# A change to a kernel

A Trainium2 kernel in raw Bass. Each change is traced through the code before it is run; then its result is given, and at the end why.

## The inputs

From the reference program:

~~~python
kernel_name = 'mk_gps_d1_gnn_r8_b4d0e2'
~~~

The reference program's inputs, by name, type and shape:

~~~text
x: float32 [1250, 1024]
src: int32 [20000]
dst: int32 [20000]
L0_gnn_W_self0: float32 [1024, 1024]
L0_gnn_W_neigh0: float32 [1024, 1024]
L0_gnn_b0: float32 [1024]
L0_gnn_W_self1: float32 [1024, 1024]
L0_gnn_W_neigh1: float32 [1024, 1024]
L0_gnn_b1: float32 [1024]
L0_mix_w_qkv: float32 [1024, 3072]
L0_mix_w_out: float32 [1024, 1024]
L0_mix_b_out: float32 [1024]
L0_mix_proj: float32 [16, 64, 256]
L0_ffn_w1: float32 [512, 1024]
L0_ffn_conv_w: float32 [512, 1, 3]
L0_ffn_conv_b: float32 [512]
L0_ffn_w2: float32 [1024, 512]
~~~

## The kernel

This version passes the check below. Parts that the changes do not touch are left out, as marked.

~~~python
from contextlib import ExitStack
import concourse.bass as bass
from concourse import mybir
F32 = mybir.dt.float32
F32R = mybir.dt.float32r
BF16 = mybir.dt.bfloat16
I32 = mybir.dt.int32
ALU = mybir.AluOpType
ACT = mybir.ActivationFunctionType
AX_X = mybir.AxisListType.X
ds = bass.ds
N, D, E = 1250, 1024, 20000
P = 128
M = 125
NT = N // M
M_EVEN = 112
KC = D // P
CT = 3
CW = 418
WIDTH = (CW, CW, N - 2 * CW)
BANK = 512
EPS_LN = 1e-5
W = 25
NW = N // W
GROUPS = ((0, 15), (15, 35), (35, NW))
WC = NT * W
EC = 4
# ... lines 28 to 34 left out
PW = 256
HID = 512
HC = HID // P
EPS_Q = 1e-5
PAIRS = NT // 2
# ... lines 40 to 47 left out
class Space:
    def __init__(self, nc, tag, at):
        self.nc, self.tag, self.at, self.place = nc, tag, at, {}
    def sb(self, name, shape, dt):
        size = 2 if dt == BF16 else 4
        for n in shape[1:]:
            size *= n
        self.place[name] = self.at
        self.at += (size + 31) // 32 * 32
        assert self.at <= SBUF_END, (self.tag, name, self.at - SBUF_END)
        return self.nc.alloc_sbuf_tensor_at(f"{self.tag}_{name}", shape, dt, offset=self.place[name])
    def over(self, name, other, shape, dt):
        return self.nc.alloc_sbuf_tensor_at(f"{self.tag}_{name}", shape, dt, offset=self.place[other])
# ... lines 61 to 71 stand in the diff
        return self.psum(name, [P, BANK])
    def sem(self, name):
        self.sems.append(self.nc.alloc_semaphore(name=f"{self.tag}_{name}"))
        return self.sems[-1]
    def hand_over(self, sems):
        self.sems = [s for s in self.sems if not any(s is h for h in sems)]
        return sems
    def take(self, sems):
        self.sems.extend(sems)
        return sems
def spread_dma(engine, to, what, sem):
    engine.dma_start(to[0:M_EVEN], what[0:M_EVEN]).then_inc(sem, 16)
    engine.dma_start(to[M_EVEN:M], what[M_EVEN:M]).then_inc(sem, 16)
def panel(w, j, width=P):
    return w[:, ds(j * width, width)].rearrange("(c p) n -> p c n", p=P)
def tile(t):
    return slice(t * M, (t + 1) * M)
def cols(t, off=0):
    return slice(t * CW + off, t * CW + off + WIDTH[t])
# ... lines 91 to 95 left out
        last = pe.matmul(out, ll, rh, start=False, stop=final)
    return last
def stage_nodes(nc, space, x, edges_dram, w_v, w_next, ident, ident_b, ones_r, xT_hi, xT_lo, adj, x_all, wide, v_dram):
# ... lines 99 to 101 left out
    with ExitStack() as stack:
        m = Pool(nc, stack, "nodes")
        wide_hi, wide_lo, wide_raw = wide
# ... lines 105 to 107 left out
        v_kept_at = space.sb("v_st", [P, 2, BANK], F32)
# ... lines 109 to 126 left out
        edges = space.sb("edges", [P, 2, NW, EC], I32)
# ... lines 128 to 159 left out
        turned_hi = m.sem("turned_hi")
        turned_lo = m.sem("turned_lo")
# ... lines 162 to 167 stand in the diff
        counted = m.sem("counted")
# ... lines 169 to 183 left out
        block = stack.enter_context(nc.Block())
        HALF = 2 * PW
        UNITS = 3 * NT
        WV = ((wide_hi[:, :, :], wide_lo[:, :, :], wide_raw[:, :, :]),
# ... lines 188 to 190 left out
        def unit(u):
            if u < NT:
                return u, slice(0, HALF), 0
            q, t = divmod(u - NT, NT)
            return t, slice(HALF + q * PW, HALF + (q + 1) * PW), 1 + q
# ... lines 196 to 204 left out
        def _(sp):
            def load_x(i):
                a, b = LOADS[i]
                spread_dma(sp, x_all[:, a:b, :], x[a * M:b * M, :].rearrange("(t p) d -> p t d", p=M), x_loaded[i])
            def load_windows(i, a, b):
                with sp.Fori(a, b) as j:
                    first = sp.value_load(start_i[0:1, ds(j, 1)], min_val=0, max_val=E)
                    sp.dma_start(edges[:, :, ds(j, 1), :].rearrange("p i a c -> p i (a c)"),
                                 edges_dram[:, ds(first, ECAP)].rearrange("i (p c) -> p i c", c=EC)
                                 ).then_inc(edges_in[i], 16)
            sp.dma_start(dst_i[0:M, :], rows(edges_dram[0, 0:E])).then_inc(dst_in, 16)
            with nc.allow_non_contiguous_dma(reason="one word of each row"):
                sp.dma_start(next_i[0:M - 1, :], rows(edges_dram[0, 0:E])[1:M, 0:1]).then_inc(next_in, 16)
            load_x(0)
            for i in range(FIRST):
                k = first_weights(i)
                sp.dma_start(wide_raw[:, k, :], panel(w_v, 0, HALF)[:, k, :]).then_inc(wv_first_in[i], 16)
                if i == 0:
                    load_x(1)
            for i in range(2, len(LOADS)):
                load_x(i)
            sp.dma_start(quart_raw[:, :, :], panel(w_v, 2, PW)).then_inc(wv_in[1], 16)
            sp.wait_ge(flag_set, 1)
            for i, (a, b) in enumerate(GROUPS):
# ... lines 229 to 234 stand in the diff
                      allow_small_or_imprecise_dtypes=True).then_inc(const_ready, 1)
            pool.memset(ident[:, :], 0.0).then_inc(const_ready, 1)
            pool.wait_ge(const_ready, 2)
            pool.affine_select(out=ident[:, :], in_=ident[:, :], compare_op=ALU.not_equal, fill=1.0,
                               base=0, pattern=[[-1, P]], channel_multiplier=1).then_inc(const_ready, 1)
            pool.wait_ge(const_ready, 3)
            pool.tensor_copy(ident_b[:, :], ident[:, :]).then_inc(const_ready, 1)
            pool.iota(iota_b[:, :], [[1, P]], base=0, channel_multiplier=0,
                      allow_small_or_imprecise_dtypes=True).then_inc(iota_ready, 1)
            pool.iota(iota_c[:, :], [[1, WC]], base=0, channel_multiplier=0,
                      allow_small_or_imprecise_dtypes=True).then_inc(iota_ready, 1)
            for i in range(1, FIRST):
                k = first_weights(i)
# ... lines 248 to 254 stand in the diff
                if u == NT - 1:
                    pool.wait_ge(v_done, NT)
                    for i, (at, w) in ((2, (slice(0, PW), panel(w_v, 3, PW))),
                                       (3, (slice(PW, HALF), panel(w_next, 0, PW)))):
                        pool.dma_start(wide_raw[:, :, at], w).then_inc(wv_in[i], 16)
        @block.vector
        def _(dve):
# ... lines 262 to 309 left out
            def split_w(i):
                hi, lo, raw = WV[i]
                dve.wait_ge(wv_hi_ready, FIRST + i)
                nc.vector.tensor_tensor(lo, raw, hi.bitcast(F32), ALU.subtract).then_inc(wv_ready, 1)
# ... lines 314 to 449 left out
            def split_w(i):
                hi, _, raw = WV[i]
                act.wait_ge(wv_in[i], 16)
                nc.scalar.copy(hi, raw).then_inc(wv_hi_ready, 1)
# ... lines 454 to 544 left out
        def _(pe):
# ... lines 546 to 605 left out
            with pe.If(every > 0):
                pe.wait_ge(window_kept, NW)
                pe.sem_inc(all_kept, 2)
                with pe.Fori(0, NW // 2) as q:
                    for i in range(2):
# ... lines 611 to 614 left out
                            group(i, base + g * (2 * GC), False, False)
# ... lines 616 to 623 stand in the diff
        wide_hi, wide_lo, wide_raw = wide
        wn_hi, wn_lo, wn_raw = (t[:, :, PW:2 * PW] for t in wide)
        ws_hi, ws_lo, ws_raw = ([t[:, :, s * P:(s + 1) * P] for s in range(2)] for t in wide)
        p_hi = space.sb("p_hi", [P, NT, PW], F32R)
        p_lo = space.sb("p_lo", [P, NT, PW], F32R)
        inv_row = space.sb("inv_row", [P, N], F32)
        b_col = space.sb("b_col", [P, KC], F32)
        mean = space.sb("mean", [P, 2, CW], F32)
        h_hi = space.sb("h_hi", [P, CT, CW], F32R)
# ... lines 633 to 639 stand in the diff
        scale = space.sb("scale", [P, 2], F32)
        ps_p = [m.bank(f"ps_p{i}") for i in range(2)]
        ps_s = [m.bank(f"ps_s{t}") for t in range(CT)]
        ps_n = [m.bank(f"ps_n{t}") for t in range(CT)]
        bias_in = m.sem("bias_in")
# ... lines 645 to 656 left out
        p_done = m.sem("p_done")
# ... lines 658 to 660 left out
        agg_done = m.sem("agg_done")
        mean_ready = m.sem("mean_ready")
        pre_ready = m.sem("pre_ready")
        h_hi_ready = m.sem("h_hi_ready")
# ... lines 665 to 670 stand in the diff
        total_summed = m.sem("total_summed")
# ... lines 672 to 677 left out
        block = stack.enter_context(nc.Block())
        NF_PAN, NCH = D // P, D // PW
        PIECES = [(ffn_w1T[2 * i * P:2 * (i + 1) * P, :], w1T_dram[:, 2 * i:2 * i + 2, :], HID, 0) for i in range(4)]
        PIECES += [(ffn_w2T[i * P:(i + 1) * P, :], w2T_dram[:, i:i + 1, :], D, 1) for i in range(4)]
        @block.sync
        def _(sp):
# ... lines 684 to 698 left out
            for f in range(NF_PAN):
# ... lines 700 to 708 left out
                sp.wait_ge(f_seen, 2 * f + 1)
                load_f(2 * f + 1)
                if f >= 4:
                    store_f(2 * f - 7)
# ... lines 713 to 727 stand in the diff
                act.wait_ge(ws_in[f % 2], 16 * (f // 2 + 1))
                nc.scalar.copy(ws_hi[f % 2], ws_raw[f % 2]).then_inc(ws_hi_ready, 1)
            def keep_p(n):
                act.wait_ge(p_done, n + 1)
# ... lines 732 to 752 left out
            for f in range(NF_PAN):
                if f % 2 == 0:
                    for n in range(f // 2 * NT, (f // 2 + 1) * NT):
# ... lines 756 to 761 stand in the diff
                    act.wait_ge(pre_ready, f * CT + t + 1)
                    if f:
                        act.wait_ge(h_out[t], 32 * f)
                    nc.scalar.activation(h_hi[:, t, 0:WIDTH[t]], pre[:, t, 0:WIDTH[t]], ACT.Relu).then_inc(h_hi_ready, 1)
# ... lines 766 to 771 left out
        def _(dve):
# ... lines 773 to 785 left out
            def sum_totals():
                dve.wait_ge(f_seen, 8)
                nc.vector.tensor_reduce(total[:, :], totals[:, :, :], AX_X, ALU.add).then_inc(total_ready, 1)
            def step():
# ... lines 790 to 795 stand in the diff
                if f == 4:
# ... lines 797 to 802 left out
                if f == 0:
# ... lines 804 to 807 left out
                    for t in range(CT):
                        dve.wait_ge(clamped, t + 1)
                        nc.vector.reciprocal(inv_row[:, cols(t)], inv_row[:, cols(t)]).then_inc(inv_ready, 1)
                    dve.wait_ge(inv_ready, CT)
# ... lines 812 to 836 stand in the diff
                    dve.wait_ge(wn_hi_ready, f // 2 + 1)
                    nc.vector.tensor_tensor(wn_lo, wn_raw, wn_hi.bitcast(F32), ALU.subtract).then_inc(wn_ready, 1)
# ... lines 839 to 842 left out
        def _(pe):
# ... lines 844 to 869 left out
            for f in range(NF_PAN):
# ... lines 871 to 888 left out
                for t in range(CT):
# ... lines 890 to 893 left out
                    for a in range(NT):
                        at = slice(f % 2 * P, (f % 2 + 1) * P)
                        pe.matmul(ps_n[t][:, 0:WIDTH[t]], p_hi[0:M, a, at], adj[0:M, a, cols(t)],
                                  start=(a == 0), stop=False)
                        last = pe.matmul(ps_n[t][:, 0:WIDTH[t]], p_lo[0:M, a, at], adj[0:M, a, cols(t)],
                                         start=False, stop=(a == NT - 1))
# ... lines 900 to 906 stand in the diff
PAIR = 2 * M
# ... lines 908 to 929 stand in the diff
        qf_hi = space.sb("qf_hi", [P, 2, 4, PAIR], F32R)
        qf_lo = space.sb("qf_lo", [P, 2, 4, PAIR], F32R)
        kvT = space.sb("kvT", [VW, 2 * NF], F32)
# ... lines 933 to 942 stand in the diff
        ps_kv = m.psum("ps_kv", [P, BANK])
# ... lines 944 to 951 stand in the diff
        wn_ready = m.sem("wn_ready")
        p_done = m.sem("p_done")
        p_hi_ready = m.sem("p_hi_ready")
        p_ready = m.sem("p_ready")
        w_hi_ready = {n: m.sem(f"w{n}_hi_ready") for n in "qk"}
        w_ready = {n: m.sem(f"w{n}_ready") for n in "qk"}
        pj_hi_ready = m.sem("pj_hi_ready")
        pj_ready = m.sem("pj_ready")
        g_done = {n: m.sem(f"{n}_done") for n in "qk"}
        t_hi_ready = {n: m.sem(f"{n}T_hi_ready") for n in "qk"}
        t_ready = {n: m.sem(f"{n}T_ready") for n in "qk"}
        z_done = m.sem("z_done")
# ... lines 964 to 968 left out
        kv_added = m.sem("kv_added")
# ... lines 970 to 979 left out
        o_kept = m.sem("o_kept")
# ... lines 981 to 984 left out
        att_out = m.sem("att_out")
        blank = m.sem("blank")
        next_in = m.sem("next_in")
        block = stack.enter_context(nc.Block())
# ... lines 989 to 994 left out
        def _(sp):
# ... lines 996 to 1001 left out
            def store(hp, s):
                sp.wait_ge(att_split, hp * STEPS + (s + 2))
                sp.dma_start(oT_hi_dram[ds(hp * P, P), s * PAIR:(s + 1) * PAIR], att_hi[:, :].bitcast(F32)).then_inc(att_out, 16)
                sp.dma_start(oT_lo_dram[ds(hp * P, P), s * PAIR:(s + 1) * PAIR], att_lo[:, :].bitcast(F32)).then_inc(att_out, 16)
            def load_v(hp):
                sp.dma_start(raw_v[0:M, :, :, :], v_dram[:, ds(hp * P, P)].rearrange("(t p) (h d) -> p t h d", p=M, h=2)
# ... lines 1008 to 1015 stand in the diff
            for hp in range(HP):
                if hp + 1 < HP:
                    sp.wait_ge(w_ready["q"], hp + 1)
# ... lines 1019 to 1029 left out
                if hp == HP - 1:
                    for c in range(CT):
                        sp.wait_ge(h_out[c], 32 * KC)
                    for c in range(CT):
                        sp.wait_ge(g_done["q"], hp * CT + (c + 1))
                        for part, dram in ((xT_hi, hT_hi_dram), (xT_lo, hT_lo_dram)):
                            sp.dma_start(part[:, :, cols(c)].bitcast(F32), panel(dram[:, cols(c)], 0, WIDTH[c])).then_inc(h_in[c], 16)
                for s in (0, 1):
                    store(hp, s)
            for s in (2, 3, 4):
# ... lines 1040 to 1046 stand in the diff
                pool.wait_ge(raw_in[n], hp * 16 + (16 if n == "q" else 0))
                nc.gpsimd.tensor_copy(w_hi[n][:, :, :], raw[n][:, :, :]).then_inc(w_hi_ready[n], 1)
            def split_att(hp, s):
                n = hp * STEPS + s
# ... lines 1051 to 1067 left out
            def split_k(hp, t):
# ... lines 1069 to 1073 left out
                else:
                    pool.wait_ge(k_odd_ready, hp * STEPS + (t // 2 + 1))
                nc.gpsimd.tensor_tensor(k_lo[0:M, t % 2, :], feat[0:M, t % 2, :], k_hi[0:M, t % 2, :].bitcast(F32),
                                        ALU.subtract).then_inc(k_ready, 1)
# ... lines 1078 to 1083 stand in the diff
            split_w("k", 1)
            for hp in range(HP):
                for s in range(STEPS):
# ... lines 1087 to 1094 left out
                if hp == HP - 1:
                    pool.wait_ge(next_in, 16)
# ... lines 1097 to 1107 stand in the diff
                    pool.wait_ge(g_done["k"], hp * CT + 2 * CT)
                    split_w("k", hp + 2)
# ... lines 1110 to 1112 left out
        def _(act):
# ... lines 1114 to 1169 left out
            def pair(hp, last=False):
# ... lines 1171 to 1184 left out
                for s in range(STEPS):
# ... lines 1186 to 1196 left out
                    if not last:
                        if s == STEPS - 1:
                            act.wait_ge(z_done, hp * (2 * NT) + 2 * NT)
# ... lines 1200 to 1208 stand in the diff
            for hp in range(HP):
                pair(hp, last=hp == HP - 1)
# ... lines 1211 to 1221 left out
        @block.vector
# ... lines 1223 to 1230 stand in the diff
                    dve.wait_ge(t_hi_ready[n], hp * (2 * CT) + (2 * t + h + 1))
                    nc.vector.tensor_tensor(headT[n][h][HALVES[1 - h], cols(t)], ps_g[BANKS[n][t][0]][r, 0:WIDTH[t]],
                                            headT[n][h][r, cols(t)].bitcast(F32), ALU.subtract).then_inc(t_ready[n], 1)
# ... lines 1234 to 1298 left out
            def keep_p(t):
                dve.wait_ge(p_hi_ready, t + 1)
                nc.vector.tensor_tensor(p_parts[t][1], ps_g[t % 2][0:M, 0:PW], p_parts[t][0].bitcast(F32),
                                        ALU.subtract).then_inc(p_ready, 1)
# ... lines 1303 to 1310 stand in the diff
            split_w("k", 1)
            for hp in range(HP):
                pair(hp, last=hp == HP - 1)
# ... lines 1314 to 1318 left out
            invert(HP - 1, 4)
            for t in range(1, FILL):
                keep_p(t)
# ... lines 1322 to 1327 stand in the diff
                    if u == 0:
                        pe.wait_ge(w_ready[n], hp + 1)
# ... lines 1330 to 1338 stand in the diff
                pe.wait_ge(feat_ready, hp * (2 * NT) + (i + 1))
# ... lines 1340 to 1426 left out
            pe.sem_inc(feat_ready, 2)
# ... lines 1428 to 1434 stand in the diff
            turn_q(HP - 1, NT - 2)
            turn_q(HP - 1, NT - 1)
            multiply(HP - 1, 3)
# ... lines 1438 to 1440 left out
            for t in range(FILL):
                pe.wait_ge(h_in[((t + 1) * M - 1) // CW], 32)
                if t >= 2:
                    pe.wait_ge(p_ready, t - 1)
# ... lines 1445 to 1453 stand in the diff
        mid = space.sb("mid", [P, 2, PW], F32)
        bias2 = space.over("bias2", "mean", [P, D], F32)
        bias = space.sb("bias", [P, D], F32)
        x_in = space.sb("x_in", [P, 2, PW], F32)
# ... lines 1458 to 1464 stand in the diff
        p_done = m.sem("p_done")
        p_hi_ready = m.sem("p_hi_ready")
        p_ready = m.sem("p_ready")
        agg_done = m.sem("agg_done")
        self_done = m.sem("self_done")
        mean_ready = m.sem("mean_ready")
        mid_ready = m.sem("mid_ready")
        mid_out = [m.sem(f"mid_out{i}") for i in range(2)]
        bias_in = m.sem("bias_in")
        bias_ready = m.sem("bias_ready")
# ... lines 1475 to 1481 left out
        block = stack.enter_context(nc.Block())
# ... lines 1483 to 1488 stand in the diff
        def _(sp):
            def load_w(n, j):
                sp.dma_start(raw[n][:, :, :], panel(w_neigh if n == "n" else w_self, j, PW)).then_inc(raw_in[n], 16)
# ... lines 1492 to 1503 left out
            def load_next(j):
                for n in "ns":
                    sp.wait_ge(w_ready[n], j + 1)
# ... lines 1507 to 1512 stand in the diff
                    sp.dma_start(out_raw[1][:, :, :], panel(w_out, 1, PW)).then_inc(out_in[1], 16)
# ... lines 1514 to 1535 left out
            sp.wait_ge(o_in, 64)
# ... lines 1537 to 1544 stand in the diff
                act.wait_ge(raw_in[n], j * 16 + 16)
                nc.scalar.copy(w_hi[n][:, :, :], raw[n][:, :, :]).then_inc(w_hi_ready[n], 1)
# ... lines 1547 to 1577 left out
            def split_w(n, j):
                dve.wait_ge(w_hi_ready[n], j + 1)
                nc.vector.tensor_tensor(w_lo[n][:, :, :], raw[n][:, :, :], w_hi[n][:, :, :].bitcast(F32),
                                        ALU.subtract).then_inc(w_ready[n], 1)
# ... lines 1582 to 1620 left out
        def _(pe):
# ... lines 1622 to 1624 left out
            def step(j, first=0):
# ... lines 1626 to 1630 left out
                for t in range(NT):
# ... lines 1632 to 1642 left out
                    last.then_inc(agg_done, 1)
            pe.sem_inc(p_done, FILL)
# ... lines 1645 to 1660 stand in the diff
        h = codes.sb("h", [P, HC, N + 2], F32)
        raw3 = codes.over("raw3", "h", [P, KC, PW], F32)
        qT = between.sb("qT", [P, KC, 2, PAIR], BF16)
# ... lines 1664 to 1676 left out
        unit = rest.sb("unit", [P, NT, 4], F32)
# ... lines 1678 to 1680 left out
        ps_s = m.bank("ps_s")
# ... lines 1682 to 1684 left out
        raw_in = m.sem("raw_in")
        w_hi_ready = m.sem("w_hi_ready")
        w_ready = m.sem("w_ready")
# ... lines 1688 to 1703 left out
        h_ready = m.sem("h_ready")
# ... lines 1705 to 1719 left out
        blank = m.sem("blank")
        chain = m.sem("chain")
        block = stack.enter_context(nc.Block())
        OWN, ALONE = 5, NT - 2
        UNITS = [(0, 0), (1, 0), (0, 1), (1, 1)] + [(t, i) for t in range(2, NT) for i in range(2)]
        place = {unit: n for n, unit in enumerate(UNITS)}
# ... lines 1726 to 1734 left out
        def _(sp):
            def load_o(t):
                for i, dram in enumerate((oT_hi_dram, oT_lo_dram)):
                    sp.dma_start(o[t % 2][:, i, :, :].bitcast(F32), dram[:, tile(t)].rearrange("(c p) n -> p c n", p=P)
                                 ).then_inc(o_in[t % 2], 16)
            def load_mid(t):
                spread_dma(sp, x1[:, t, :], mid_dram[tile(t), :], m_in[t])
            for i in range(2):
                sp.wait_ge(mid_out[i], 16 * (D // PW * NT // 2 + 1))
            for t in range(3):
                load_mid(t)
            for t in range(2, NT):
                sp.wait_ge(x_done, place[t - 2, 1] + 1)
                load_o(t)
                if t + 1 < NT:
                    load_mid(t + 1)
            for u in range(OWN, NT):
                sp.wait_ge(res_ready, u + 1)
                if u < ALONE:
                    sp.wait_ge(added, u + 1)
                spread_dma(sp, out[tile(u), :], x1[:, u, :], res_out[1])
            sp.wait_ge(res_out[0], 32 * OWN)
            sp.wait_ge(res_out[1], 32 * (NT - OWN))
        @block.gpsimd
        def _(pool):
            pool.dma_start(raw3[:, :, :], panel(w_out, 3, PW)).then_inc(raw_in, 16)
            pool.wait_ge(raw_in, 16)
            pool.dma_start(w1T[:, :, :], w1T_dram).then_inc(f_in, 16)
            pool.dma_start(w2T[:, :, :], w2T_dram).then_inc(f_in, 16)
# ... lines 1764 to 1769 stand in the diff
                                        ALU.add).then_inc(added, 1)
                if u < OWN:
                    pool.wait_ge(added, u + 1)
                    pool.wait_ge(res_ready, u + 1)
                    spread_dma(pool, out[tile(u), :], x1[:, u, :], res_out[0])
        @block.tensor
        def _(pe):
# ... lines 1777 to 1901 left out
            def split_w(i, raw):
                nc.scalar.copy(w_parts[1][:, i - 2, 0, :, :], raw).then_inc(w_hi_ready, 1)
# ... lines 1904 to 2027 left out
            def split_w(n):
                dve.wait_ge(w_hi_ready, n + 1)
                nc.vector.tensor_tensor(w_parts[1][:, n, 1, :, :], (out_raw2, raw3)[n][:, :, :],
                                        w_parts[1][:, n, 0, :, :].bitcast(F32),
                                        ALU.subtract).then_inc(w_ready, 1)
# ... lines 2033 to 2169 left out
def program(nc, x, edges, W_self0, W_neigh0, b0, W_self1, W_neigh1, b1, w_qkv, w_out, b_out, proj,
# ... lines 2171 to 2173 left out
    adj_dram, v_dram = dram("adj_dram", (M, NT, N)), dram("v", (N, D))
    hT_hi, hT_lo = dram("hT_hi", (D, N)), dram("hT_lo", (D, N))
    oT_hi, oT_lo = dram("oT_hi", (D, N)), dram("oT_lo", (D, N))
    mid = dram("mid", (N, D))
    w1T_dram, w2T_dram = dram("w1T", (P, KC, HID), BF16), dram("w2T", (P, HC, D), BF16)
    small = Space(nc, "all", SBUF_FIRST)
    ident = small.sb("ident", [P, P], F32)
    ident_b = small.sb("ident_b", [P, P], BF16)
    ones_r = small.sb("ones_r", [P, P], F32R)
    unit_w = small.sb("unit_w", [P, 2], F32)
    inv_col = small.sb("inv_col", [P, NT], F32)
    turned = Space(nc, "turned", small.at)
    xT_hi = turned.sb("hi", [P, KC, N], F32R)
    xT_lo = turned.sb("lo", [P, KC, N], F32R)
    graph = Space(nc, "graph", turned.at)
    adj = graph.sb("adj", [P, NT, N], F32R)
# ... lines 2190 to 2199 stand in the diff
    late = Space(nc, "late", later.at)
    w1_hi, w1_lo = {"n": late.sb("wn_hi", [P, KC, PW], F32R)}, {"n": late.sb("wn_lo", [P, KC, PW], F32R)}
    adj1 = late.sb("adj", [P, PAIRS, NT, 2 * M], F32R)
    p_at = SBUF_END - 8 * NT * PW
# ... lines 2204 to 2212 stand in the diff
    panel_size = 4 * PW * KC
    freed = Space(nc, "freed", late.place["wn_hi"])
    out_parts = [freed.sb("out_first", [P, 2, 2, KC, PW], F32R)]
    out_raw2 = freed.sb("out_raw2", [P, KC, PW], F32)
    o_kept = [freed.sb("o_even", [P, 2, KC, M], F32R), later.over("o_odd", "next_raw", [P, 2, KC, M], F32R)]
# ... lines 2218 to 2227 stand in the diff
          "L0_gnn_b1", "L0_mix_w_qkv", "L0_mix_w_out", "L0_mix_b_out", "L0_mix_proj", "L0_ffn_w1", "L0_ffn_conv_w",
# ... lines 2229 to 2247 left out
~~~

## The check

Each version is built for the chip and then run in the instruction-level simulator with its race detector on. The run must end, and the outputs must be finite and agree with the reference within bounds. A version can fail by a data race, a semaphore race, a deadlock, NaN or inf, wrong values, a read of memory that it has not written, or a refusal by the build. The simulator fills memory that was never written with NaN and refuses most reads of bytes that still belong to an earlier tile.

## Change 1, to the kernel above

~~~diff
--- before.py
+++ after.py
@@ -61,11 +61,11 @@
 class Pool:
     def __init__(self, nc, stack, tag):
         self.nc, self.stack, self.tag, self.sems = nc, stack, tag, []
-        stack.callback(self.close)
+    def clear(self):
+        self.nc.clear_and_free_semaphores(self.sems)
     def close(self):
-        if self.sems:
-            self.nc.clear_and_free_semaphores(self.sems)
-            self.nc.all_engine_barrier()
+        self.clear()
+        self.nc.all_engine_barrier()
     def psum(self, name, shape, dt=F32):
         return self.stack.enter_context(self.nc.psum_tensor(f"{self.tag}_{name}", shape, dt))
     def bank(self, name):
@@ -162,6 +162,7 @@
         v_done = m.sem("v_done")
         v_kept = m.sem("v_kept")
         v_out = [m.sem(f"v_out{i}") for i in range(2)]
+        v_last_out = m.sem("v_last_out")
         dst_in = m.sem("dst_in")
         src_in = m.sem("src_in")
         next_in = m.sem("next_in")
@@ -229,6 +230,9 @@
                 load_windows(i, a, b)
             sp.dma_start(src_i[0:M, :], rows(edges_dram[1, 0:E])).then_inc(src_in, 16)
             sp.wait_ge(src_in, 16)
+            t, at, _ = unit(UNITS - 1)
+            sp.wait_ge(v_kept, UNITS)
+            sp.dma_start(v_dram[tile(t), at], v_kept_at[0:M, (UNITS - 1) % 2, 0:at.stop - at.start]).then_inc(v_last_out, 16)
         @block.gpsimd
         def _(pool):
             pool.iota(limit[:, :], [[W, NW + 1]], base=0, channel_multiplier=0,
@@ -248,7 +252,7 @@
                 pool.wait_ge(wv_hi_ready, i + 1)
                 nc.gpsimd.tensor_tensor(wide_lo[:, k, :], wide_raw[:, k, :], wide_hi[:, k, :].bitcast(F32),
                                         ALU.subtract).then_inc(wv_rest_ready, 1)
-            for u in range(UNITS):
+            for u in range(UNITS - 1):
                 t, at, _ = unit(u)
                 pool.wait_ge(v_kept, u + 1)
                 pool.dma_start(v_dram[tile(t), at], v_kept_at[0:M, u % 2, 0:at.stop - at.start]).then_inc(v_out[u % 2], 16)
@@ -616,8 +620,8 @@
                         group(i, base + (ER - 2 * GC), False, True)
                         pe.wait_ge(all_hot_used, base + (ER + 2 * GC))
                         pe.sem_inc(all_done, 1)
-        return m.hand_over(v_out)
-def stage_sage0(nc, space, w_neigh, w_self, bias, ffn_w1T, ffn_w2T, xT_hi, xT_lo, adj, adj_dram, wide, inv_col,
+        return m, m.hand_over([*v_out, v_last_out])
+def stage_sage0(nc, space, before, w_neigh, w_self, bias, ffn_w1T, ffn_w2T, xT_hi, xT_lo, adj, adj_dram, wide, inv_col,
                 ident, ones_r, unit_w, hT_hi_dram, hT_lo_dram, w1T_dram, w2T_dram, w_next):
     with ExitStack() as stack:
         m = Pool(nc, stack, "sage0")
@@ -633,7 +637,7 @@
         h_lo = space.sb("h_lo", [P, CT, CW], F32R)
         pre = space.over("pre", "h_lo", [P, CT, CW], F32)
         raw_f = space.sb("raw_f", [P, D], F32)
-        next_raw = space.over("next_raw", "raw_f", [P, KC, P], F32)
+        next_hi, next_lo, next_raw = (t[:, :, PW:PW + P] for t in wide)
         tern = space.sb("tern", [P, D], BF16)
         totals = space.sb("totals", [P, 2, 4], F32)
         total = space.sb("total", [P, 2], F32)
@@ -665,6 +669,7 @@
         h_ready = m.sem("h_ready")
         h_out = [m.sem(f"h_out{t}") for t in range(CT)]
         next_in = m.sem("next_in")
+        next_hi_ready = m.sem("next_hi_ready")
         f_in = m.sem("f_in")
         f_seen = m.sem("f_seen")
         total_ready = m.sem("total_ready")
@@ -713,15 +718,19 @@
                 if f + 2 < NF_PAN:
                     sp.wait_ge(s_done, (f + 1) * CT)
                     load_ws(f + 2)
-                if f == NF_PAN - 1:
-                    sp.wait_ge(f_seen, 2 * f + 2)
-                    sp.dma_start(next_raw[:, :, :], panel(w_next, 0)).then_inc(next_in, 16)
+                if f == NF_PAN - 2:
+                    sp.wait_ge(p_done, NCH * NT)
+                    sp.dma_start(next_raw, panel(w_next, 0)).then_inc(next_in, 16)
                 for t in range(CT):
+                    sp.wait_ge(h_hi_ready, f * CT + t + 1)
+                    sp.dma_start(hT_hi_dram[f * P:(f + 1) * P, cols(t)], h_hi[:, t, 0:WIDTH[t]].bitcast(F32)).then_inc(h_out[t], 16)
                     sp.wait_ge(h_ready, f * CT + t + 1)
-                    sp.dma_start(hT_hi_dram[f * P:(f + 1) * P, cols(t)], h_hi[:, t, 0:WIDTH[t]].bitcast(F32)).then_inc(h_out[t], 16)
                     sp.dma_start(hT_lo_dram[f * P:(f + 1) * P, cols(t)], h_lo[:, t, 0:WIDTH[t]].bitcast(F32)).then_inc(h_out[t], 16)
             sp.wait_ge(adj_out, 32)
             sp.wait_ge(tern_out, 16 * 8)
+        @block.gpsimd
+        def _(pool):
+            before.clear()
         @block.scalar
         def _(act):
             def split_ws(f):
@@ -756,6 +765,9 @@
                         keep_p(n)
                     if f == 0:
                         split_ws(1)
+                if f == NF_PAN - 1:
+                    act.wait_ge(next_in, 16)
+                    nc.scalar.copy(next_hi, next_raw).then_inc(next_hi_ready, 1)
                 ffn_piece(2 * f)
                 ffn_piece(2 * f + 1)
                 for t in range(CT):
@@ -790,6 +802,25 @@
                 dve.wait_ge(total_summed, 1)
                 link(nc.vector.tensor_scalar(unit_w[:, :], ps_p[1][:, 300:302], 1.0 / (HID * D), EPS_Q, ALU.mult, ALU.max))
                 nc.vector.reciprocal(scale[:, :], unit_w[:, :]).then_inc(scale_ready, 1)
+            def before_relu(f, t):
+                n = f * CT + t
+                wide_t = slice(0, WIDTH[t])
+                dve.wait_ge(agg_done, n + 1)
+                if n >= 2:
+                    dve.wait_ge(pre_ready, n - 1)
+                nc.vector.tensor_tensor(mean[:, n % 2, wide_t], ps_n[t][:, wide_t], inv_row[:, cols(t)],
+                                        ALU.mult).then_inc(mean_ready, 1)
+                dve.wait_ge(mean_ready, n + 1)
+                if f:
+                    dve.wait_ge(h_out[t], 32 * f)
+                nc.vector.scalar_tensor_tensor(pre[:, t, wide_t], ps_s[t][:, wide_t], b_col[:, f:f + 1],
+                                               mean[:, n % 2, wide_t], ALU.add, ALU.add).then_inc(pre_ready, 1)
+            def low_part(f, t):
+                n = f * CT + t
+                wide_t = slice(0, WIDTH[t])
+                dve.wait_ge(h_hi_ready, n + 1)
+                nc.vector.scalar_tensor_tensor(h_lo[:, t, wide_t], pre[:, t, wide_t], 0.0, h_hi[:, t, wide_t].bitcast(F32),
+                                               ALU.max, ALU.subtract).then_inc(h_ready, 1)
             split_ws(0)
             dve.wait_ge(bias_in, 16)
             for f in range(NF_PAN):
@@ -812,25 +843,17 @@
                 if f >= 4:
                     clip(2 * f - 8)
                     clip(2 * f - 7)
-                for t in range(CT):
-                    n = f * CT + t
-                    wide_t = slice(0, WIDTH[t])
-                    dve.wait_ge(agg_done, n + 1)
-                    if n >= 2:
-                        dve.wait_ge(pre_ready, n - 1)
-                    nc.vector.tensor_tensor(mean[:, n % 2, wide_t], ps_n[t][:, wide_t], inv_row[:, cols(t)],
-                                            ALU.mult).then_inc(mean_ready, 1)
-                    dve.wait_ge(mean_ready, n + 1)
-                    if f:
-                        dve.wait_ge(h_out[t], 32 * f)
-                    nc.vector.scalar_tensor_tensor(pre[:, t, wide_t], ps_s[t][:, wide_t], b_col[:, f:f + 1],
-                                                   mean[:, n % 2, wide_t], ALU.add, ALU.add).then_inc(pre_ready, 1)
-                for t in range(CT):
-                    n = f * CT + t
-                    wide_t = slice(0, WIDTH[t])
-                    dve.wait_ge(h_hi_ready, n + 1)
-                    nc.vector.scalar_tensor_tensor(h_lo[:, t, wide_t], pre[:, t, wide_t], 0.0, h_hi[:, t, wide_t].bitcast(F32),
-                                                   ALU.max, ALU.subtract).then_inc(h_ready, 1)
+                if f == NF_PAN - 1:
+                    dve.wait_ge(next_hi_ready, 1)
+                    nc.vector.tensor_tensor(next_lo, next_raw, next_hi.bitcast(F32), ALU.subtract)
+                    for t in range(CT):
+                        before_relu(f, t)
+                        low_part(f, t)
+                else:
+                    for t in range(CT):
+                        before_relu(f, t)
+                    for t in range(CT):
+                        low_part(f, t)
                 if f + 2 < NF_PAN:
                     split_ws(f + 2)
                 if f % 2 == 0 and f // 2 + 1 < NCH:
@@ -900,7 +923,7 @@
                     last.then_inc(agg_done, 1)
                 if f == 0:
                     turn_degrees()
-        return m.hand_over(h_out), m.hand_over([next_in])[0], next_raw
+        return m, m.hand_over(h_out), (next_hi, next_lo)
 HEADS, HD, NF = 16, 64, 256
 HP = HEADS // 2
 VW = HD + 2
@@ -908,22 +931,16 @@
 STEPS = NT // 2
 EPS_Z = 1e-6
 FILL = 6
-def stage_attention(nc, space, w_qkv, proj, xT_hi, xT_lo, ident, v_dram, oT_hi_dram, oT_lo_dram,
-                    hT_hi_dram, hT_lo_dram, next_raw, w_next, wn_hi, wn_lo, p_parts, v_out, h_out, k_first_in, k_first, adj,
-                    adj_dram):
+def stage_attention(nc, space, before, w_qkv, proj, xT_hi, xT_lo, ident, v_dram, oT_hi_dram, oT_lo_dram,
+                    hT_hi_dram, hT_lo_dram, next_raw, w_next, wn_hi, wn_lo, p_parts, v_out, h_out, k_first):
     with ExitStack() as stack:
         m = Pool(nc, stack, "att")
         raw = {n: space.sb(f"raw_{n}", [P, KC, P], F32) for n in "qk"}
         w_hi = {n: space.sb(f"w{n}_hi", [P, KC, P], F32R) for n in "qk"}
         w_lo = {n: space.sb(f"w{n}_lo", [P, KC, P], F32R) for n in "qk"}
-        headT = {n: [space.sb(f"{n}T_{h}", [P, N], F32R) for h in range(2)] for n in "qk"}
-        raw_v = space.sb("raw_v", [P, NT, 2, HD], F32)
-        v_hi = space.sb("v_hi", [P, NT, 2, VW], F32R)
-        v_lo = space.sb("v_lo", [P, NT, 2, VW], F32R)
-        raw_p = space.sb("raw_p", [P, 2 * NF], F32)
-        pj_hi = space.sb("pj_hi", [P, 2 * NF], F32R)
-        pj_lo = space.sb("pj_lo", [P, 2 * NF], F32R)
-        neg_max = space.sb("neg_max", [P, 2, 2], F32)
+        headT = {"q": [space.sb(f"qT_{h}", [P, N], F32R) for h in range(2)], "k": [space.sb("kT_0", [P, N], F32R)]}
+        att_hi = space.sb("att_hi", [P, PAIR], F32R)
+        att_lo = space.sb("att_lo", [P, PAIR], F32R)
         feat = space.sb("feat", [P, 2, 2 * NF], F32)
         k_hi = space.sb("k_hi", [P, 2, 2 * NF], F32R)
         k_lo = space.sb("k_lo", [P, 2, 2 * NF], F32R)
@@ -933,10 +950,16 @@
         kv_hi = space.sb("kv_hi", [P, 4, P], F32R)
         kv_lo = space.sb("kv_lo", [P, 4, P], F32R)
         num = space.sb("num", [P, 2, PAIR], F32)
+        headT["k"].append(space.sb("kT_1", [P, N], F32R))
+        raw_v = space.sb("raw_v", [P, NT, 2, HD], F32)
+        v_hi = space.sb("v_hi", [P, NT, 2, VW], F32R)
+        v_lo = space.sb("v_lo", [P, NT, 2, VW], F32R)
+        raw_p = space.sb("raw_p", [P, 2 * NF], F32)
+        pj_hi = space.sb("pj_hi", [P, 2 * NF], F32R)
+        pj_lo = space.sb("pj_lo", [P, 2 * NF], F32R)
+        neg_max = space.sb("neg_max", [P, 2, 2], F32)
         den = space.sb("den", [P, 2, PAIR], F32)
         att = space.sb("att", [P, PAIR], F32)
-        att_hi = space.sb("att_hi", [P, PAIR], F32R)
-        att_lo = space.sb("att_lo", [P, PAIR], F32R)
         ps_g = [m.psum(f"ps_g{i}", [P, BANK]) for i in range(2)]
         ps_z = [m.psum(f"ps_z{i}", [P, BANK]) for i in range(2)]
         ps_t = [m.psum(f"ps_t{i}", [P, BANK]) for i in range(2)]
@@ -944,8 +967,6 @@
         ps_o = m.psum("ps_o", [P, BANK])
         m.take(v_out)
         m.take(h_out)
-        m.take([k_first_in])
-        adj_in = [m.sem(f"adj_in{i}") for i in range(PAIRS)]
         raw_in = {n: m.sem(f"raw_{n}_in") for n in "qkvp"}
         h_in = [m.sem(f"h_in{c}") for c in range(CT)]
         wn_hi_ready = m.sem("wn_hi_ready")
@@ -1008,8 +1029,8 @@
                              ).then_inc(raw_in["v"], 16)
             load_w("q", 0)
             load_p(0)
-            for i in range(2):
-                sp.wait_ge(v_out[i], 16 * 3 * NT // 2)
+            for i, stores in enumerate((3 * NT // 2, 3 * NT // 2 - 1, 1)):
+                sp.wait_ge(v_out[i], 16 * stores)
             load_v(0)
             load_w("k", 1)
             sp.dma_start(next_raw[:, :, :], panel(w_next, 0, PW)).then_inc(next_in, 16)
@@ -1040,7 +1061,6 @@
                 store(HP - 1, s)
             for c in range(CT):
                 sp.wait_ge(h_in[c], 32)
-            sp.wait_ge(att_out, 32 * HP * STEPS + 32)
         @block.gpsimd
         def _(pool):
             def split_w(n, hp):
@@ -1078,6 +1098,7 @@
             pool.sem_inc(k_ready, 2)
             pool.sem_inc(att_split, 1)
             pool.sem_inc(att_out, 32)
+            before.clear()
             pool.wait_ge(blank, 2)
             split_v(0)
             pool.wait_ge(g_done["k"], CT)
@@ -1097,11 +1118,6 @@
                     for n in "qk":
                         pool.wait_ge(w_ready[n], HP)
                     nc.gpsimd.tensor_copy(wn_hi[:, :, :], next_raw[:, :, :]).then_inc(wn_hi_ready, 1)
-                    pool.wait_ge(z_done, HP * 2 * NT)
-                    pool.wait_ge(kv_added, HP * NT + 2)
-                    pool.wait_ge(g_done["q"], HP * CT)
-                    for i in range(PAIRS):
-                        spread_dma(pool, adj[:, i, :, :].bitcast(F32), adj_dram[:, :, 2 * i * M:2 * (i + 1) * M], adj_in[i])
                 for s in (0, 1):
                     split_att(hp, s)
                 if hp + 2 < HP:
@@ -1200,9 +1216,8 @@
                             split_p(hp + 1)
                         if s in KEEP:
                             keep("k", hp + 1, KEEP[s])
-            for n, there, what in (("k", k_first_in, k_first), ("q", raw_in["q"], raw["q"])):
-                act.wait_ge(there, 16)
-                nc.scalar.copy(w_hi[n][:, :, :], what[:, :, :]).then_inc(w_hi_ready[n], 1)
+            act.wait_ge(raw_in["q"], 16)
+            nc.scalar.copy(w_hi["q"][:, :, :], raw["q"][:, :, :]).then_inc(w_hi_ready["q"], 1)
             split_p(0)
             for t in range(CT):
                 keep("k", 0, t)
@@ -1223,8 +1238,7 @@
         def _(dve):
             def split_w(n, hp):
                 dve.wait_ge(w_hi_ready[n], hp + 1)
-                what = k_first if n == "k" and hp == 0 else raw[n]
-                nc.vector.tensor_tensor(w_lo[n][:, :, :], what[:, :, :], w_hi[n][:, :, :].bitcast(F32),
+                nc.vector.tensor_tensor(w_lo[n][:, :, :], raw[n][:, :, :], w_hi[n][:, :, :].bitcast(F32),
                                         ALU.subtract).then_inc(w_ready[n], 1)
             def keep(n, hp, t):
                 for h, r in enumerate(HALVES):
@@ -1303,8 +1317,8 @@
             nc.vector.memset(v_hi[:, :, :, HD:HD + 1].bitcast(F32), 1.0)
             nc.vector.memset(v_hi[:, :, :, HD + 1:VW].bitcast(F32), 0.0).then_inc(blank, 1)
             nc.vector.memset(v_lo[:, :, :, HD:VW].bitcast(F32), 0.0).then_inc(blank, 1)
-            for n in "kq":
-                split_w(n, 0)
+            dve.sem_inc(w_hi_ready["k"], 1)
+            split_w("q", 0)
             split_p(0)
             for t in range(CT):
                 keep("k", 0, t)
@@ -1322,6 +1336,7 @@
         @block.tensor
         def _(pe):
             def gemm(n, hp, first, count, start_up=False):
+                hi, lo = k_first if start_up else (w_hi[n], w_lo[n])
                 for u in range(first, first + count):
                     t, k = divmod(u, KC)
                     bank, whose, ahead, c = BANKS[n][t]
@@ -1330,9 +1345,9 @@
                     if k == 0 and not (start_up and whose == "q"):
                         pe.wait_ge(t_ready[whose], hp * (2 * CT) + 2 * (ahead * CT + c))
                     out = ps_g[bank][:, 0:WIDTH[t]]
-                    pe.matmul(out, w_hi[n][:, k, :], xT_hi[:, k, cols(t)], start=(k == 0), stop=False)
-                    pe.matmul(out, w_hi[n][:, k, :], xT_lo[:, k, cols(t)], start=False, stop=False)
-                    last = pe.matmul(out, w_lo[n][:, k, :], xT_hi[:, k, cols(t)], start=False, stop=(k == KC - 1))
+                    pe.matmul(out, hi[:, k, :], xT_hi[:, k, cols(t)], start=(k == 0), stop=False)
+                    pe.matmul(out, hi[:, k, :], xT_lo[:, k, cols(t)], start=False, stop=False)
+                    last = pe.matmul(out, lo[:, k, :], xT_hi[:, k, cols(t)], start=False, stop=(k == KC - 1))
                     if k == KC - 1:
                         last.then_inc(g_done[n], 1)
             def project(n, hp, t, i):
@@ -1428,7 +1443,7 @@
             pe.sem_inc(kv_added, 2)
             pe.sem_inc(q_turned, 2)
             pe.sem_inc(out_done, 1)
-            pe.wait_ge(blank, 2)
+            pe.sem_inc(w_ready["k"], 1)
             gemm("k", 0, 0, CT * KC, start_up=True)
             for hp in range(HP):
                 pair(hp, last=hp == HP - 1)
@@ -1445,9 +1460,9 @@
                 exact_product(pe, ps_g[t % 2][0:M, 0:PW],
                               [(xT_hi[:, k, tile(t)], xT_lo[:, k, tile(t)], wn_hi[:, k, :], wn_lo[:, k, :])
                                for k in range(KC)]).then_inc(p_done, 1)
-        return m.hand_over(adj_in)
-def stage_sage1(nc, space, w_neigh, w_self, b_graph, b_out, x, w_out, hT_hi, hT_lo, inv_col, mid_dram, raw, w_hi, w_lo, adj,
-                adj_in, p_parts, oT_hi_dram, oT_lo_dram, out_parts, out_raw, o_first):
+        return m, m.hand_over([att_out])[0]
+def stage_sage1(nc, space, before, w_neigh, w_self, b_graph, b_out, x, w_out, hT_hi, hT_lo, inv_col, mid_dram, raw, w_hi, w_lo, adj,
+                adj_dram, att_out, p_parts, oT_hi_dram, oT_lo_dram, out_parts, out_raw, o_first):
     with ExitStack() as stack:
         m = Pool(nc, stack, "sage1")
         mean = space.sb("mean", [P, 2, PW], F32)
@@ -1458,7 +1473,8 @@
         ps_p = [m.bank(f"ps_p{i}") for i in range(2)]
         ps_a = [m.bank(f"ps_a{i}") for i in range(2)]
         ps_s = [m.bank(f"ps_s{i}") for i in range(2)]
-        m.take(adj_in)
+        m.take([att_out])
+        adj_in = [m.sem(f"adj_in{i}") for i in range(PAIRS)]
         raw_in = {n: m.sem(f"raw_{n}_in") for n in "ns"}
         w_hi_ready = {n: m.sem(f"w{n}_hi_ready") for n in "ns"}
         w_ready = {n: m.sem(f"w{n}_ready") for n in "ns"}
@@ -1483,6 +1499,7 @@
         NPAN = D // PW
         SPLIT_AFTER = (1, 6)
         S_AFTER = NT - 3
+        BIAS_AFTER = 3
         of = lambda t: slice(t % 2 * M, (t % 2 + 1) * M)
         p_hi, p_lo = zip(*p_parts)
         @block.sync
@@ -1507,6 +1524,7 @@
                     load_w(n, j + 1)
             def step(j, last=False):
                 if last:
+                    sp.wait_ge(att_out, 32 * HP * STEPS + 32)
                     sp.wait_ge(w_ready["n"], NPAN)
                     sp.dma_start(out_raw[0][:, :, :], panel(w_out, 0, PW)).then_inc(out_in[0], 16)
                     sp.wait_ge(w_ready["s"], NPAN)
@@ -1537,8 +1555,13 @@
             sp.wait_ge(out_in[2], 16)
         @block.gpsimd
         def _(pool):
-            pool.wait_ge(bias_in, 32)
-            nc.gpsimd.tensor_tensor(bias[:, :], bias[:, :], bias2[:, :], ALU.add).then_inc(bias_ready, 1)
+            pool.wait_ge(att_out, 32 * HP * STEPS + 32)
+            for i in range(PAIRS):
+                if i == BIAS_AFTER:
+                    pool.wait_ge(bias_in, 32)
+                    nc.gpsimd.tensor_tensor(bias[:, :], bias[:, :], bias2[:, :], ALU.add).then_inc(bias_ready, 1)
+                spread_dma(pool, adj[:, i, :, :].bitcast(F32), adj_dram[:, :, 2 * i * M:2 * (i + 1) * M], adj_in[i])
+            before.clear()
         @block.scalar
         def _(act):
             def split_w(n, j):
@@ -1645,16 +1668,17 @@
             step(0, first=FILL)
             with pe.Fori(1, NPAN) as j:
                 step(j)
-        return m.hand_over(mid_out)
+        return m, m.hand_over(mid_out)
 GROUPS_T = tuple((t, t + 2) for t in range(0, NT, 2))
 NG = len(GROUPS_T)
 LAST_T = NT - 1
 def whose(u):
     return next(g for g, (a, b) in enumerate(GROUPS_T) if a <= min(u + 1, LAST_T) < b)
-def stage_tail(nc, codes, between, rest, w_out, mid_dram, oT_hi_dram, oT_lo_dram, conv_w, conv_b, w1T_dram, w2T_dram, out,
+def stage_tail(nc, codes, between, rest, before, w_out, mid_dram, oT_hi_dram, oT_lo_dram, conv_w, conv_b, w1T_dram, w2T_dram, out,
                ident, ident_b, unit_w, w_parts, out_raw2, o, mid_out):
     with ExitStack() as stack:
         m = Pool(nc, stack, "tail")
+        stack.callback(m.close)
         x1 = codes.sb("x1", [P, NT, D], F32)
         w1T = codes.sb("w1T", [P, KC, HID], BF16)
         w2T = codes.sb("w2T", [P, HC, D], BF16)
@@ -1764,6 +1788,7 @@
             with nc.allow_non_contiguous_dma(reason="a few words a partition"):
                 pool.dma_start(cw[:, :, :], conv_w.rearrange("(c p) a w -> p c (a w)", p=P)).then_inc(c_in, 16)
                 pool.dma_start(cb[:, :], conv_b.rearrange("(c p) -> p c", p=P)).then_inc(c_in, 16)
+            before.clear()
             for u in range(ALONE):
                 pool.wait_ge(part_ready, u + 1)
                 nc.gpsimd.tensor_tensor(x1[0:M, u, BANK:D], res[0:M, u % 2, :], x1[0:M, u, BANK:D],
@@ -2190,10 +2215,10 @@
     x_all = graph.over("x_all", "adj", [P, NT, D], F32)
     wide = (graph.sb("wide_hi", [P, KC, 2 * PW], F32R), graph.sb("wide_lo", [P, KC, 2 * PW], F32R),
             graph.over("wide_raw", "wide_lo", [P, KC, 2 * PW], F32))
-    v_out = stage_nodes(nc, Space(nc, "nodes", graph.at), x, edges, w_qkv[:, 2 * D:3 * D], W_neigh0, ident, ident_b, ones_r,
+    nodes, v_out = stage_nodes(nc, Space(nc, "nodes", graph.at), x, edges, w_qkv[:, 2 * D:3 * D], W_neigh0, ident, ident_b, ones_r,
                 xT_hi, xT_lo, adj, x_all, wide, v_dram)
-    h_out, k_first_in, k_first = stage_sage0(
-        nc, Space(nc, "sage0", graph.at), W_neigh0, W_self0, b0, ffn_w1T, ffn_w2T, xT_hi, xT_lo, adj, adj_dram,
+    sage0, h_out, k_first = stage_sage0(
+        nc, Space(nc, "sage0", graph.at), nodes, W_neigh0, W_self0, b0, ffn_w1T, ffn_w2T, xT_hi, xT_lo, adj, adj_dram,
         wide, inv_col, ident, ones_r, unit_w, hT_hi, hT_lo, w1T_dram, w2T_dram, w_qkv[:, D:2 * D])
     later = Space(nc, "later", turned.at)
     next_raw = later.sb("next_raw", [P, KC, PW], F32)
@@ -2204,9 +2229,9 @@
     p_all = nc.alloc_sbuf_tensor_at("late_p", [P, NT, 2, PW], F32R, offset=p_at)
     p_parts = [(p_all[0:M, NT - 1 - t, 0, :], p_all[0:M, NT - 1 - t, 1, :]) for t in range(NT)]
     att = Space(nc, "att", later.at)
-    adj_in = stage_attention(nc, att, w_qkv, proj, xT_hi, xT_lo, ident, v_dram, oT_hi, oT_lo,
-                    hT_hi, hT_lo, next_raw, W_neigh1, w1_hi["n"], w1_lo["n"], p_parts, v_out, h_out, k_first_in, k_first,
-                    adj1, adj_dram)
+    attention, att_out = stage_attention(nc, att, sage0, w_qkv, proj, xT_hi, xT_lo, ident, v_dram, oT_hi, oT_lo,
+                    hT_hi, hT_lo, next_raw, W_neigh1, w1_hi["n"], w1_lo["n"], p_parts, v_out, h_out, k_first)
+    assert graph.place["wide_hi"] >= att.place["att_lo"] and att.place["kT_1"] >= graph.place["wide_lo"] + 4 * (KC * 2 * PW - P)
     assert att.place["wq_lo"] == late.place["adj"] and att.at <= p_at + 8 * PW * (NT - FILL)
     w1_raw = {"n": next_raw, "s": late.sb("raw_s", [P, KC, PW], F32)}
     w1_hi["s"], w1_lo["s"] = late.sb("ws_hi", [P, KC, PW], F32R), late.sb("ws_lo", [P, KC, PW], F32R)
@@ -2218,10 +2243,10 @@
     between = Space(nc, "tail1", freed.at)
     out_parts.append(nc.alloc_sbuf_tensor_at("late_out_second", [P, 2, 2, KC, PW], F32R, offset=late.at - 4 * panel_size))
     assert freed.place["out_raw2"] >= late.place["adj"] + 8000 * 2 and freed.place["o_even"] <= late.place["adj"] + 10000 * 3
-    mid_out = stage_sage1(nc, Space(nc, "sage1", late.at), W_neigh1, W_self1, b1, b_out, x, w_out, xT_hi, xT_lo, inv_col, mid,
-                w1_raw, w1_hi, w1_lo, adj1, adj_in, p_parts, oT_hi, oT_lo, out_parts[0], (next_raw, w1_raw["s"], out_raw2), o_kept)
+    sage1, mid_out = stage_sage1(nc, Space(nc, "sage1", late.at), attention, W_neigh1, W_self1, b1, b_out, x, w_out, xT_hi, xT_lo, inv_col, mid,
+                w1_raw, w1_hi, w1_lo, adj1, adj_dram, att_out, p_parts, oT_hi, oT_lo, out_parts[0], (next_raw, w1_raw["s"], out_raw2), o_kept)
     codes, rest = Space(nc, "tail0", small.at), Space(nc, "tail2", late.at)
-    stage_tail(nc, codes, between, rest, w_out, mid, oT_hi, oT_lo, ffn_conv_w, ffn_conv_b, w1T_dram, w2T_dram, out,
+    stage_tail(nc, codes, between, rest, sage1, w_out, mid, oT_hi, oT_lo, ffn_conv_w, ffn_conv_b, w1T_dram, w2T_dram, out,
                ident, ident_b, unit_w, out_parts, out_raw2, o_kept, mid_out)
     assert between.at <= late.at - 4 * panel_size
 INPUTS = ["x", "L0_gnn_W_self0", "L0_gnn_W_neigh0", "L0_gnn_b0", "L0_gnn_W_self1", "L0_gnn_W_neigh1",
~~~

### Trace

1. The hunks in order.
- `Pool`: `close` leaves the stack callback; `clear` is split off.
- Nodes: `v_last_out` is added; the last of `UNITS` stores moves from Pool to SP, on slot `(UNITS - 1) % 2`.
- Sage0: `next_raw` leaves `raw_f` for columns `PW:PW+P` of `wide`; `next_hi`/`next_lo` are made here; the `h_hi` store goes ahead of the `h_ready` wait; `before_relu`/`low_part` interleave at f = 7; Pool runs `before.clear()`.
- Attention: the SBUF order changes (`att_hi`, `att_lo` forward; `kT_1`, `raw_v`, `v_*`, `pj_*`, `neg_max` back); `adj_in` leaves; `k_first` is a ready pair; `w_hi_ready["k"]` and `w_ready["k"]` get bare increments; PE's `blank` wait goes.
- Sage1: takes `att_out`, makes `adj_in`, Pool loads `adj`. Tail: closes itself and clears sage1. Driver: arguments and one assertion.

2. Clears. Could a stage clear a semaphore still waited on? The old `close` cleared directly after the Block and put its barrier after the clear, so the passing code already relies on the Block's end to collect the engines. The new clear runs one Block later, on semaphores no later stage names, apart from those handed over. `hand_over` removes `v_out`+`v_last_out`, `h_out`, `att_out` and `mid_out` from the lists. `before.clear()` is traced after the new stage's semaphores are allocated, so a freed number is not reused in that stage. Closed.

3. V stores. UNITS = 30. Pool now does u = 0..28: 15 on slot 0 and 14 on slot 1; SP does u = 29. Attention waits `(15, 14, 1)` times 16 over the three semaphores. The SP store waits for `v_kept` 30. Counts agree.

4. Next weights. At f = 6 SP waits `p_done` 40, the last chunk's product, before overwriting `wide_raw[:, :, 256:384]`. `wide_raw` lies over `wide_lo`, so `next_lo` is `next_raw` minus `next_hi` in place, the form already used for `wn_lo`. ACT waits `next_in` 16, DVE waits `next_hi_ready` 1. The subtraction has no increment, but the Block's end separates it from attention's PE. Closed.

5. Sage0 at f = 7. `before_relu(7, t)` needs `agg_done` and `h_out[t]` 224 (stores of f = 0..6). ACT needs `pre_ready` 21+t+1, then writes `h_hi` and increments `h_hi_ready`; `low_part(7, t)` waits for that. No cycle: ACT's weight copy waits only for `next_in`, issued at f = 6. The store of `h_hi[:, 0]` at f = 7 brings `h_out[0]` towards 256, and no printed sage0 wait asks for 256. At the end SP waits only `adj_out` and `tern_out`. So these last reads of `h_hi` and `h_lo` enter attention in flight, which is what the handing over of `h_out` is for.

6. Start-up counts in attention. `pe.sem_inc(w_ready["k"], 1)` stands before PE's own wait for 1. DVE's next increment brings the total to 2 only together with PE's. `w_hi_ready["k"]` gets 1 from DVE, 2 with Pool's copy, and `split_w("k", 1)` waits for 2. PE's lost `blank` wait: Pool waits `blank` 2 before `split_v(0)`, so PE's later reads of V can inherit that order. Nothing fails here.

7. New attention layout. Let T be `turned.at`. `next_raw` takes 8192, so attention starts at T+8192. Relative offsets: the raw and weight pairs end at 24576; `qT_0`, `qT_1`, `kT_0` (5024 each) at 39648; `att_hi`, `att_lo` (1024 each) at 41696; `feat`, `k_hi`, `k_lo` at 53984; `qf_hi`, `qf_lo` at 69984; `kvT` 72032; `kv_hi`, `kv_lo` 76128; `num` 78144; `kT_1` 83168; `raw_v` 88288; `v_hi` 93568; `v_lo` 98848; `raw_p` 100896; `pj_hi` 102944; `pj_lo` 104992; `neg_max` 105024; `den` 107040; `att` 108064.

8. Do early writes hit `k_first`? `adj` takes 50016 from T, so `wide_hi` is T+50016 and `wide_lo` T+66400. `att_lo` ends at T+49888. `kT_1` starts at T+86336, above T+82272 where the used columns of `wide_lo` end. Between them lie `feat` to `num`, built from products PE issues after `gemm("k", 0, ...)`; the Trainium skill's TensorE page says matmuls complete in program order. The assertions hold and the new `k_first` is covered.

9. Do early writes hit the in-flight `h_hi`? `graph.at` is T+82784. Sage0: `p_hi` to T+93024, `p_lo` to T+103264, `inv_row` to T+108288, `b_col` to T+108320, `mean` (3360) to T+111680, `h_hi` T+111680 to T+116704, `h_lo` from T+116704. Attention's `pj_lo` is T+8192+102944 = T+111136 to T+113184. Bytes T+111680 to T+113184 are also `h_hi[:, 0, :]`, whose part 0 runs to T+113352. `neg_max`, `den` and `att` also lie on `h_hi`.

10. Was this so before? In the old order `pj_lo` ended at 66496, or T+74688, clear of `h_hi`. Only `den`, `att`, `att_hi` and `att_lo` lay over `h_hi`, written after features and products of the first heads; any wait that covers them is in lines left out. The rearrangement moves `pj_lo`, written during start-up, onto those bytes.

11. Is anything ordering the write? DVE's start is printed whole: three memsets, `sem_inc`, `split_w("q", 0)`, then `split_p(0)`. ACT's is `wait_ge(raw_in["q"], 16)`, a copy, `split_p(0)`. SP begins `load_w("q", 0)`, `load_p(0)`, with no printed wait on `h_out` before them. The printed `h_out` wait stands under `if hp == HP - 1:`. The bodies of `split_p` and `load_p` are left out; they would have to hold a wait for `h_out[0]` 256, though the old places needed none. Waits on `tern_out` or `raw_in` do not help: the Trainium skill's DMA page says completion is not FIFO per issuing engine and only the full count of a transfer's own semaphore shows it done. So DVE writes `pj_lo` over the source of the last `h_hi` store with no printed order.

12. Remaining places. `att_out` gets 32 + 40·32 = 1312, which equals sage1's `32 * HP * STEPS + 32`. Pool waits for it before filling `adj`, on whose bytes `att_hi`/`att_lo` lie, and SP waits for it before the last loads. The bias addition precedes pair 3, and `bias_in` depends on loads alone as far as printed. No fault found.

13. Weighing. The counts close and the new assertions guard `k_first`, but no assertion covers `h_hi`. The leading fault is the unordered pair: the `h_hi` store of f = 7, t = 0 against the first `pj_lo` write. Timing would often let the store finish first, so values may come out right, but nothing printed orders them. A covering wait inside the unprinted bodies is the main way to a pass. The forecast is a data race.

Verdict before the run: it fails with a data race (chance of passing: 36 in 100).

### Result

The version passed the check. It also gave the right result on a Trainium2 chip.

## Why change 1 passed

A near version failed with a data race:

~~~text
RaceCondition: Single-core race (core 0)
WRITE(late_p_6406) without proper synchronization with prior op READ(att_att_hi_6435) that updates att_att_out to 1296, but this WRITE only waited on att_att_out >= 1280. The prior op is SDMA packets on HWDGE queue of SP (qSPDynamicHW) engines 0,1,2,3,4,5,6,7,8,9,10,11,12,13,14,15 (#284 on engine 0).
Prior Instruction I-6640 :  SP DMACopy wait:S[att_att_split]>=41 out=[dt.float32@oT_hi_set+1121000:[[1250, 128], [1, 250]]] in=[dt.float32@att_att_hi_6435_set:[[250, 128], [1, 250]]] queue=qSPDynamicHW mode=Copy oob_is_err=True cce_op=AluOpType.bypass single_packet=False ant_dge_precooked=True  update:S[att_att_out]+=16
[cut]
~~~

From that version to this one:

~~~diff
--- before.py
+++ after.py
@@ -940,4 +940,6 @@
         w_lo = {n: space.sb(f"w{n}_lo", [P, KC, P], F32R) for n in "qk"}
         headT = {"q": [space.sb(f"qT_{h}", [P, N], F32R) for h in range(2)], "k": [space.sb("kT_0", [P, N], F32R)]}
+        att_hi = space.sb("att_hi", [P, PAIR], F32R)
+        att_lo = space.sb("att_lo", [P, PAIR], F32R)
         feat = space.sb("feat", [P, 2, 2 * NF], F32)
         k_hi = space.sb("k_hi", [P, 2, 2 * NF], F32R)
@@ -959,6 +961,4 @@
         den = space.sb("den", [P, 2, PAIR], F32)
         att = space.sb("att", [P, PAIR], F32)
-        att_hi = space.sb("att_hi", [P, PAIR], F32R)
-        att_lo = space.sb("att_lo", [P, PAIR], F32R)
         ps_g = [m.psum(f"ps_g{i}", [P, BANK]) for i in range(2)]
         ps_z = [m.psum(f"ps_z{i}", [P, BANK]) for i in range(2)]
@@ -2232,5 +2232,5 @@
     attention, att_out = stage_attention(nc, att, sage0, w_qkv, proj, xT_hi, xT_lo, ident, v_dram, oT_hi, oT_lo,
                     hT_hi, hT_lo, next_raw, W_neigh1, w1_hi["n"], w1_lo["n"], p_parts, v_out, h_out, k_first)
-    assert graph.place["wide_hi"] >= att.place["feat"] and att.place["kT_1"] >= graph.place["wide_lo"] + 4 * (KC * 2 * PW - P)
+    assert graph.place["wide_hi"] >= att.place["att_lo"] and att.place["kT_1"] >= graph.place["wide_lo"] + 4 * (KC * 2 * PW - P)
     assert att.place["wq_lo"] == late.place["adj"] and att.at <= p_at + 8 * PW * (NT - FILL)
     w1_raw = {"n": next_raw, "s": late.sb("raw_s", [P, KC, PW], F32)}
~~~

The change drops attention's final `sp.wait_ge(att_out, 32 * HP * STEPS + 32)`, which protected this in the passing kernel, so the last `att_hi`/`att_lo` stores run on into sage1.

In the near version those tiles ended the attention space. The assertion `att.at <= p_at + 8 * PW * (NT - FILL)` keeps that space off only the first `FILL` parts, so its tail may lie under the later `p_parts`, which sage1 writes from `step(0, first=FILL)`. The message shows it: the store waiting `att_att_split` >= 41 (7·5 + 6) raises `att_out` to 1296, while the `late_p` write was covered only to 1280 = 32 + 39·32.

Here `att_hi` and `att_lo` stand before `feat`, at offsets 39648 to 41696 of the attention space. That is inside `adj1` (16384 to 66384). Pool fills `adj1` only after `att_out` 1312, and SP waits for the same count before its last-step loads. The tail now holds `den` and `att`, which are not the sources of `store`.

The early `pj_lo` write over `h_hi` is ordered too. `load_w("q", 0)` follows the `h_hi` stores on SP. ACT waits `raw_in["q"]` 16, and DVE's `split_w("q", 0)` waits for ACT before `split_p(0)`. The DMA page states that a later completion on an engine's queue means earlier descriptors have finished reading.

The trace in hindsight. Step 11 went wrong: "Waits on `tern_out` or `raw_in` do not help". It took the rule about a DMA's writes landing and applied it to a DMA that only reads SBUF. The DMA page separates the two: within one queue of one engine, a later completion guarantees that earlier reads are finished.

The printed lines supply most of the rest. The `h_hi` store has 128 partitions as its slowest dimension, so it uses all 16 engines of SP's queue. The body of attention's `load_w` is left out, but it fills `raw["q"]`, a `[P, KC, P]` tile, so a load of the whole tile has the same slowest dimension and the same engines. ACT's `act.wait_ge(raw_in["q"], 16)` and DVE's `split_w("q", 0)` come before DVE's `split_p(0)`. The overlap computed in step 9 is real but ordered; step 13 repeats the false finding.

Step 12 named the waits that protect `att_hi` under `adj`, but no step compared the attention tail with `late_p`, where the near version failed once the final `att_out` wait was dropped.

To carry over. When a stage's final store wait moves into the next stage, check every later tile over the store's source for that wait. For a source being overwritten, also check whether the writer waits on a later DMA that uses the same engines of the same queue, which per the DMA page means the earlier read is finished.
